# A change to a kernel

A Trainium2 kernel in Tile for eight cores. Each change is traced through the code before it is run; then its result is given, and at the end why.

## The inputs

From the reference program:

~~~python
kernel_name = 'mk_perceiver_d1_seqx_r2_49ff15'
~~~

The reference program's inputs, by name, type and shape, before any split over the cores:

~~~text
x: bfloat16 [1, 512, 512]
ctx_768: bfloat16 [1, 8192, 384]
L0_xattn_Wq: bfloat16 [512, 1024]
L0_xattn_Wk: bfloat16 [384, 1024]
L0_xattn_Wv: bfloat16 [384, 1024]
L0_xattn_Wo: bfloat16 [1024, 512]
L0_xattn_bo: bfloat16 [512]
L0_attn_Wq: bfloat16 [512, 512]
L0_attn_Wk: bfloat16 [512, 512]
L0_attn_Wv: bfloat16 [512, 512]
L0_attn_Wo: bfloat16 [512, 512]
L0_ffn_router_w: bfloat16 [512, 8]
L0_ffn_w_in: bfloat16 [8, 512, 512]
L0_ffn_b_in: bfloat16 [8, 512]
L0_ffn_w_out: bfloat16 [8, 512, 512]
L0_ffn_b_out: bfloat16 [8, 512]
~~~

## The kernel

This version passes the check below.

~~~python
import math
import ml_dtypes
import numpy as np
import concourse.bass as bass
import concourse.tile as tile
from concourse import mybir
BF = mybir.dt.bfloat16
F32 = mybir.dt.float32
ACT = mybir.ActivationFunctionType
ALU = mybir.AluOpType
GROUPS = [list(range(8))]
NC = 8
EPS = 1e-5
BIG = 3.0e38
RLO, RHI = 2.0**-100, 2.0**60
def input_shard_spec():
    ax = ("core_a", "core_b", "hbm")
    return {
        "x": (None, ax, None),
        "ctx_768": (None, ax, None),
        "L0_attn_Wq": (ax, None),
        "L0_attn_Wk": (ax, None),
        "L0_attn_Wv": (ax, None),
        "L0_attn_Wo": (ax, None),
    }
def _tables():
    bf = ml_dtypes.bfloat16
    cst = np.zeros((128, 272), np.float32)
    cst[:, 0:128] = np.eye(128)
    for r in range(8):
        for xx in range(16):
            cst[16 * r + xx, 128 + xx] = 1.0
    cst[:, 144:272] = 1.0
    inv = (1.0 / 10000.0 ** (np.arange(0, 32, 2, dtype=np.float32) / np.float32(32))).astype(np.float32)
    pos = np.arange(512, dtype=np.float32)
    fr = np.outer(pos, inv).astype(np.float32)
    cos, sin = np.cos(fr), np.sin(fr)
    rope = np.zeros((8, 128, 4, 64), np.float32)
    sc = -1.0 / math.sqrt(32.0)
    for d in range(128):
        j = d % 32
        f = j % 16
        sg = -1.0 if j < 16 else 1.0
        for r in range(8):
            p = slice(64 * r, 64 * r + 64)
            rope[r, d, 0] = cos[p, f]
            rope[r, d, 1] = sg * sin[p, f]
            rope[r, d, 2] = cos[p, f] * sc
            rope[r, d, 3] = sg * sin[p, f] * sc
    mask = np.zeros((8, 128, 4, 8, 16), np.float32)
    t, r, xx = np.meshgrid(np.arange(4), np.arange(8), np.arange(16), indexing="ij")
    tok = 64 * r + 16 * t + xx
    for c in range(8):
        for i in range(128):
            mask[c, i] = np.where(tok > 64 * c + i % 64, BIG, 0.0)
    return cst.astype(bf), rope.reshape(8, 128, 256), mask.reshape(8, 128, 512).astype(bf)
class Kernel:
    slow = False
    def __init__(self, tc, ins, outs, tabs):
        self.tc, self.nc, self.ins, self.outs, self.tabs = tc, tc.nc, ins, outs, tabs
    def load(self):
        nc, sp, ins = self.nc, self.sp, self.ins
        cst_d, rope_d, mask_d = self.tabs
        S, A = nc.sync, nc.scalar
        pid = nc.sync.partition_id()
        self.junk = sp.tile([128, 512], BF, name="junk")
        nc.vector.memset(self.junk[:], 0.0)
        self.x0 = sp.tile([64, 512], BF, name="x0")
        S.dma_start(out=self.x0[:], in_=ins["x"][0])
        self.cst = sp.tile([128, 272], BF, name="cst")
        A.dma_start(out=self.cst[:], in_=cst_d[:, :])
        self.ctx = [sp.tile([128, 4, 384], BF, tag=("kall", "cx1")[i], name=f"ctx{i}") for i in range(2)]
        cv = ins["ctx_768"][0].rearrange("(k p) c -> p k c", p=128)
        wqv = ins["L0_xattn_Wq"][:, :].rearrange("(c p) n -> p c n", p=128)
        wkv = ins["L0_xattn_Wk"][:, :].rearrange("(c p) n -> p c n", p=128)
        wvv = ins["L0_xattn_Wv"][:, :].rearrange("(c p) n -> p c n", p=128)
        self.wq = sp.tile([128, 4, 1024], BF, tag="wq", name="wq")
        self.wk = [sp.tile([128, 3, n], BF, name=f"wk{n}") for n in (256, 768)]
        self.wv = [sp.tile([128, 3, n], BF, name=f"wv{n}") for n in (256, 768)]
        A.dma_start(out=self.wq[:, :, 0:512], in_=wqv[:, :, 0:512])
        S.dma_start(out=self.ctx[0][:], in_=cv[:, 0:4, :])
        A.dma_start(out=self.wk[0][:], in_=wkv[:, :, 0:256])
        S.dma_start(out=self.ctx[1][:], in_=cv[:, 4:8, :])
        A.dma_start(out=self.wv[0][:], in_=wvv[:, :, 0:256])
        self.aw = sp.tile([128, 2, 512], BF, name="aw")
        self.bo = sp.tile([64, 512], BF, name="bo")
        self.rope = sp.tile([128, 4, 64], F32, name="rope")
        self.mask = sp.tile([128, 512], BF, name="mask")
        self.wrb = sp.tile([128, 4, 8], BF, name="wrb")
        self.bout = sp.tile([128, 512], BF, name="bout")
        nc.gpsimd.memset(self.bout[:], 0.0)
        self.late = []
        self.late.append((self.wk[1][:], wkv[:, :, 256:1024]))
        self.late.append((self.wv[1][:], wvv[:, :, 256:1024]))
        for k, n in enumerate(("Wq", "Wk", "Wv", "Wo")):
            self.late.append((self.aw[64 * (k % 2) : 64 * (k % 2) + 64, k // 2, :], ins[f"L0_attn_{n}"][:, :]))
        self.late.append((self.wq[:, :, 512:1024], wqv[:, :, 512:1024]))
        self.late.append((self.bo[:], ins["L0_xattn_bo"][:].unsqueeze(0).to_broadcast([64, 512])))
        self.late.append((self.rope[:].rearrange("p a b -> p (a b)"), rope_d[bass.ds(pid, 1), :, :].rearrange("o p f -> (o p) f")))
        self.late.append((self.mask[:], mask_d[bass.ds(pid, 1), :, :].rearrange("o p f -> (o p) f")))
        self.late.append((self.wrb[:], ins["L0_ffn_router_w"][:, :].rearrange("(c p) n -> p c n", p=128)))
        self.late.append((self.bout[0:8, :], ins["L0_ffn_b_out"][:, :]))
        self.wo = sp.tile([128, 8, 512], BF, name="wo")
        self.win = [sp.tile([128, 4, 512], BF, name=f"win{e}") for e in range(8)]
        self.wout = [sp.tile([128, 4, 512], BF, name=f"wout{e}") for e in range(6)]
        wov = ins["L0_xattn_Wo"][:, :].rearrange("(c p) n -> p c n", p=128)
        self.bulk = [(self.wo[:, 0:4, :], wov[:, 0:4, :]), (self.wo[:, 4:8, :], wov[:, 4:8, :])]
        self.bulk += [(self.win[e][:], ins["L0_ffn_w_in"][e].rearrange("(c p) n -> p c n", p=128)) for e in range(8)]
        self.bulk += [(self.wout[e][:], ins["L0_ffn_w_out"][e].rearrange("(c p) n -> p c n", p=128)) for e in range(6)]
        self.ident = self.cst[:, 0:128]
        self.sel = self.cst[:, 128:144]
        self.mhalf = sp.tile([128, 1], F32, name="mhalf")
        nc.gpsimd.memset(self.mhalf[:], -0.5)
        self.id32 = sp.tile([64, 64], F32, name="id32")
        nc.gpsimd.tensor_copy(self.id32[:], self.cst[0:64, 0:64])
        self.wr = sp.tile([128, 4, 8], F32, name="wr")
    def late_weights(self):
        w = self.sp.tile([128, 2, 4, 512], BF, tag="wq", name="wout67")
        for e in (6, 7):
            self.wout.append(w[:, e - 6])
            self.bulk.append((w[:, e - 6], self.ins["L0_ffn_w_out"][e].rearrange("(c p) n -> p c n", p=128)))
    def load_late(self, behind):
        self.bin = self.sp.tile([8, 512], BF, tag="xn", name="bin")
        self.late.append((self.bin[:], self.ins["L0_ffn_b_in"][:, :]))
        for k, (dst, src) in enumerate(self.late):
            d = self.nc.sync.dma_start(out=dst, in_=src)
            self.after(d, behind)
    def load_bulk(self, behind):
        if not self.bulk:
            return
        dst, src = self.bulk.pop(0)
        d = self.nc.sync.dma_start(out=dst, in_=src)
        self.after(d, behind)
    def after(self, late, early):
        if self.slow:
            return
        self.tc.add_manual_dep(late.ins, early.ins.name, mybir.DependencyInfo(mybir.DependencyClass.Sync, mybir.DependencyReason.DATA), reason="paced load")
    def wcol(self, w, c, j):
        return w[0][:, c, 128 * j : 128 * j + 128] if j < 2 else w[1][:, c, 128 * j - 256 : 128 * j - 128]
    def kvbank(self, dt=F32):
        return self.pp.tile([128, 512 if dt is F32 else 1024], dt, tag="kv", name="kvb", bufs=1)
    def sbank(self):
        return self.ps.tile([128, 2, 512], F32, tag="s", name="sb", bufs=3)
    def obank(self):
        return self.pp.tile([128, 512], F32, tag="o", name="ob", bufs=1)
    def bank(self):
        return self.ps.tile([128, 512], F32, tag="b", name="bk", bufs=6)
    def warm(self, n, d):
        for _ in range(n):
            self.nc.tensor.matmul(d, lhsT=self.junk[:, 0:128], rhs=self.junk[:], start=True, stop=True)
    def layernorm(self, src, tag, fp32=False, sb=None, fill=0):
        nc, sp = self.nc, self.sp
        st = sp.tile([64, 6], F32, name=f"st{tag}")
        nc.vector.bn_stats(out=st[:], in_=src)
        if sb is not None:
            nc.scalar.copy(sb, src)
        mv = sp.tile([64, 2], F32, name=f"mv{tag}")
        nc.vector.bn_aggr(out=mv[:], in_=st[:])
        ve = sp.tile([64, 1], F32, name=f"ve{tag}")
        nc.vector.tensor_scalar(ve[:], mv[:, 1:2], EPS, None, ALU.add)
        rs = sp.tile([64, 1], F32, name=f"rs{tag}")
        nc.gpsimd.tensor_tensor(rs[:], ve[:], self.mhalf[0:64, :], op=ALU.pow)
        dt = F32 if fp32 else BF
        xn = sp.tile([64, 512], dt, tag="xf" if fp32 else "xn", name=f"xn{tag}")
        self.ln = nc.vector.tensor_scalar(xn[:], src if sb is None else sb, mv[:, 0:1], rs[:], ALU.subtract, ALU.mult)
        if fill:
            self.warm(fill, self.obank()[:])
        ps = self.obank()[:] if fp32 else self.obank()[:].bitcast(BF)
        ident = self.id32[:] if fp32 else self.ident[0:64, 0:64]
        for c in range(4):
            nc.tensor.transpose(ps[:, 64 * c : 64 * c + 64], xn[:, 128 * c : 128 * c + 128], ident)
        xt = sp.tile([128, 4, 64], BF, name=f"xt{tag}")
        nc.vector.tensor_copy(xt[:].rearrange("p c t -> p (c t)"), ps[:, 0:256])
        if not fp32:
            return xt
        x32 = sp.tile([128, 4, 64], F32, name=f"x32{tag}")
        nc.scalar.copy(x32[:].rearrange("p c t -> p (c t)"), ps[:, 0:256])
        return xt, x32
    def front(self):
        nc, sp = self.nc, self.sp
        self.qm = [sp.tile([128, 256], BF, name=f"qm{h}") for h in range(2)]
        self.qall = [sp.tile([128, 8, 256], BF, tag=f"qall{h}", name=f"qall{h}") for h in range(2)]
        self.xta = self.layernorm(self.x0[:], "a", fill=10)
    def proj_q(self, h, cc):
        nc = self.nc
        ps = self.kvbank()
        for d in range(4):
            for c in range(4):
                nc.tensor.matmul(ps[:, 64 * d : 64 * d + 64], lhsT=self.wq[:, c, 512 * h + 128 * d : 512 * h + 128 * d + 128], rhs=self.xta[:, c, :], start=c == 0, stop=c == 3)
        nc.vector.tensor_copy(self.qm[h][:], ps[:, 0:256])
        inc = cc.remote_dma_broadcast_einops(self.qall[h][:], self.qm[h][:], remote_sem=cc.sems[10 + h], repeat="R p f -> S p R f")
        cc.wait_inc(cc.sems[10 + h], inc, acquire=[self.qall[h][:]])
    def ctx_transpose(self, i):
        nc, sp = self.nc, self.sp
        self.ctxT[i] = sp.tile([128, 3, 512], BF, name=f"ctxT{i}")
        for c in range(3):
            ps = self.sbank()[:].rearrange("p a n -> p (a n)").bitcast(BF)
            for k in range(4):
                nc.tensor.transpose(ps[:, 128 * k : 128 * k + 128], self.ctx[i][:, k, 128 * c : 128 * c + 128], self.ident)
            if c % 2 == 0:
                nc.vector.tensor_copy(self.ctxT[i][:, c, :], ps[:, 0:512])
            else:
                nc.scalar.copy(self.ctxT[i][:, c, :], ps[:, 0:512])
    def weights_exchange(self, cc):
        nc, sp = self.nc, self.sp
        wt = sp.tile([128, 2, 4, 128], BF, name="wtl")
        ps = self.kvbank(BF)
        for g in range(2):
            for c in range(4):
                o = (4 * g + c) * 128
                nc.tensor.transpose(ps[:, o : o + 128], self.aw[:, g, 128 * c : 128 * c + 128], self.ident)
        nc.vector.tensor_copy(wt[:, 0].rearrange("p c o -> p (c o)"), ps[:, 0:512])
        nc.vector.tensor_copy(wt[:, 1].rearrange("p c o -> p (c o)"), ps[:, 512:1024])
        dv = self.wt[:].rearrange("p g c w (r o) -> p g (c w) r o", r=8)
        sv = wt[:].rearrange("p g c (w o) -> p g (c w) o", w=2)
        for h in range(2):
            inc = cc.remote_dma_broadcast_einops(dv[:, h], sv[:, h], remote_sem=cc.sems[8 + h], repeat="R p m o -> S p m R o")
            cc.wait_inc(cc.sems[8 + h], inc, acquire=[self.wt[:, h]])
    def rotated_weights(self, c, u, behind):
        sv = self.wt[:, 0, c].rearrange("p w (h u j) -> p (w h) u j", u=2, j=16)
        dv = self.wrot[:, c].rearrange("p w (h u j) -> p (w h) u j", u=2, j=16)
        self.after(self.nc.vector.tensor_copy(dv[:, :, u, :], sv[:, :, 1 - u, :]), behind)
    def proj_k(self, j, i, ps=None):
        nc = self.nc
        ps = self.kvbank() if ps is None else ps
        for c in range(3):
            nc.tensor.matmul(ps[:], lhsT=self.wcol(self.wk, c, j), rhs=self.ctxT[i][:, c, :], start=c == 0, stop=c == 2)
        self.KT[j, i] = self.sp.tile([128, 512], BF, tag=f"KT{i}", name=f"KT{i}", bufs=2)
        nc.vector.tensor_copy(self.KT[j, i][:], ps[:])
    def proj_v(self, j, i, ps=None):
        nc = self.nc
        ps = self.kvbank() if ps is None else ps
        for k in range(4):
            for c in range(3):
                nc.tensor.matmul(ps[:, 128 * k : 128 * k + 128], lhsT=self.ctxT[i][:, c, 128 * k : 128 * k + 128], rhs=self.wcol(self.wv, c, j), start=c == 0, stop=c == 2)
        self.V[j, i] = self.Vb[i][j % 2]
        nc.vector.tensor_copy(self.V[j, i][:, :, :, 0:64], ps[:].rearrange("p (k a d) -> p k a d", k=4, a=2))
    def alloc_kv(self):
        sp = self.sp
        self.KT, self.V = {}, {}
        self.Vb = [[sp.tile([128, 4, 2, 65], BF, name=f"V{i}{k}") for k in range(2)] for i in range(2)]
        for v in self.Vb[0] + self.Vb[1]:
            self.nc.gpsimd.memset(v[:, :, :, 64:65], 1.0)
        self.recv = [sp.tile([128, 4, 256], BF, name=f"recv{j}") for j in range(8)]
        self.wt = sp.tile([128, 2, 4, 2, 512], BF, tag="wt", name="wtall")
        self.wrot = sp.tile([128, 4, 2, 512], BF, name="wrot")
        self.OT = [sp.tile([128, 64], BF, name=f"OT{j}") for j in range(8)]
    def qk(self, u):
        nc = self.nc
        j, hq, kp = u // 8, (u // 4) % 2, u % 4
        s = self.sbank()
        for i in range(2):
            k = 2 * kp + i
            for a in range(2):
                p = slice(64 * a, 64 * a + 64)
                q = self.qall[j // 4][p, :, 64 * (j % 4) + 32 * hq : 64 * (j % 4) + 32 * hq + 32].rearrange("p r (t x) -> p t r x", t=2)
                nc.tensor.matmul(s[:, a, 256 * i : 256 * i + 256], lhsT=self.KT[j, k // 4][p, 128 * (k % 4) : 128 * (k % 4) + 128], rhs=q, start=True, stop=not self.slow)
            if self.slow:
                self.subtract_max(s, j, hq, i)
        P = self.sp.tile([128, 2, 512], BF, tag="P", name="P", bufs=4)
        self.exps[u] = nc.scalar.activation(out=P[:], in_=s[:], func=ACT.Exp, scale=0.125)
        self.P[u] = P
    def pv(self, u, cc):
        nc = self.nc
        j, hq, kp = u // 8, (u // 4) % 2, u % 4
        if kp == 0:
            self.O = self.obank()
        P, O = self.P.pop(u), self.O
        for i in range(2):
            k = 2 * kp + i
            for a in range(2):
                for t in range(2):
                    o = 65 * (2 * t + a)
                    nc.tensor.matmul(O[:, o : o + 65], lhsT=P[:, a, 256 * i + 128 * t : 256 * i + 128 * t + 128], rhs=self.V[j, k // 4][:, k % 4, a, :], start=(k == 0 and a == 0 and t == 0), stop=(k == 7), skip_group_check=True)
        if kp == 3:
            if hq == 0:
                self.osb = self.sp.tile([128, 4, 4, 64], BF, tag="osb", name="osb", bufs=2)
            osb = self.osb
            ov = O[:, 0:260].rearrange("p (t a f) -> p t a f", t=2, a=2)
            nc.vector.tensor_copy(osb[:, 2 * hq : 2 * hq + 2, 0:2, :], ov[:, :, :, 0:64])
            if u == 63:
                nc.scalar.copy(osb[:, 2 * hq : 2 * hq + 2, 2:4, :], ov[:, :, :, 64:65].to_broadcast([128, 2, 2, 64]))
        if kp == 3 and u < 63:
            lb = self.sp.tile([128, 2, 2, 1], F32, tag="lb", name="lb", bufs=2)
            nc.vector.tensor_copy(lb[:], ov[:, :, :, 64:65])
            nc.vector.tensor_copy(osb[:, 2 * hq : 2 * hq + 2, 2:4, :], lb[:].to_broadcast([128, 2, 2, 64]))
        if kp == 3:
            if hq == 1:
                inc = cc.remote_dma_broadcast_einops(self.recv[j][:], osb[:].rearrange("p t a f -> p t (a f)"), remote_sem=cc.sems[j], rearrange="R (S p) t f -> S (R p) t f")
                cc.wait_inc(cc.sems[j], inc, acquire=[self.recv[j][:]])
    def combine(self, j, bank=None):
        nc = self.nc
        ps = (bank or self.kvbank)()
        r = self.recv[j]
        for g in (1, 0):
            for t in range(4):
                nc.tensor.matmul(ps[:, 64 * g + 16 * t : 64 * g + 16 * t + 16], lhsT=r[:, t, 128 * g : 128 * g + 128], rhs=self.sel, start=True, stop=True)
        rinv = self.sp.tile([128, 64], F32, tag="rinv", name="rinv", bufs=2)
        cb = self.sp.tile([128, 128], F32, tag="comb", name="comb")
        nc.vector.tensor_copy(cb[:], ps[:, 0:128])
        nc.vector.reciprocal(rinv[:], cb[:, 64:128])
        nc.vector.tensor_tensor(self.OT[j][:], cb[:, 0:64], rinv[:], op=ALU.mult)
        self.in_range(j, rinv)
    def in_range(self, j, rinv):
        if self.slow:
            return
        g = self.nc.gpsimd
        if j == 0:
            self.ok = self.sp.tile([128, 64], F32, name="ok")
            g.memset(self.ok[:], 1.0)
        for k, (lim, op) in enumerate(((RLO, ALU.is_ge), (RHI, ALU.is_le))):
            c = self.sp.tile([128, 64], F32, tag=f"rc{k}", name=f"rc{k}")
            g.tensor_scalar(c[:], rinv[:], lim, None, op)
            g.tensor_tensor(self.ok[:], self.ok[:], c[:], op=ALU.mult)
    def cross(self):
        nc, tc = self.nc, self.tc
        self.exps, self.P = {}, {}
        self.ctxT = [None, None]
        shared = [r[:] for r in self.recv] + [self.wt[:]] + [q[:] for q in self.qall] + ([self.mall[:]] if self.slow else [])
        with tc.collective(replica_groups=GROUPS, shared_outs=shared, sems=13) as cc:
            self.proj_q(0, cc)
            self.ctx_transpose(0)
            if self.slow:
                self.load_late(None)
                self.ctx_transpose(1)
                self.proj_q(1, cc)
                self.late_weights()
                self.max_pass(cc)
            self.proj_k(0, 0)
            if not self.slow:
                self.ctx_transpose(1)
            self.qk(0)
            self.proj_k(0, 1, self.obank()[:])
            if not self.slow:
                self.load_late(self.exps[0])
            self.proj_v(0, 0)
            for s in range(32):
                j, r = s // 4, s % 4
                for u in (2 * s + 1, 2 * s + 2):
                    if u < 64:
                        self.qk(u)
                if r % 2:
                    self.between(s, cc)
                if s > 0:
                    self.pv(2 * s - 1, cc)
                if r % 2:
                    self.pv(2 * s, cc)
                    self.project(j, r)
                else:
                    self.project(j, r)
                    self.pv(2 * s, cc)
                if s == 10:
                    self.after(nc.vector.tensor_copy(self.wr[:], self.wrb[:]), self.exps[20])
                if 17 <= s < 25:
                    self.rotated_weights((s - 17) // 2, (s - 17) % 2, self.exps[2 * s])
                if s >= 6:
                    self.load_bulk(self.exps[2 * s])
            self.pv(63, cc)
            self.wo_mm(5)
            self.wo_mm(6)
            self.warm(6, self.sbank()[:, 0, :])
    def between(self, s, cc):
        nc = self.nc
        j, r = s // 4, s % 4
        if s == 3:
            self.weights_exchange(cc)
        if s == 5 and not self.slow:
            self.proj_q(1, cc)
            self.late_weights()
        if s == 9:
            ps = self.kvbank(BF)
            for d in range(4):
                nc.tensor.transpose(ps[:, 8 * d : 8 * d + 8], self.bin[:, 128 * d : 128 * d + 128], self.ident[0:8, 0:8])
            self.binT = self.sp.tile([128, 32], F32, name="binT")
            nc.vector.tensor_copy(self.binT[:].rearrange("p (e d) -> p e d", d=4), ps[:, 0:32].rearrange("p (d e) -> p e d", e=8))
        if 1 < j < 7 and r == 3:
            self.combine(j - 2)
        if s == 29:
            self.combine(5)
        if s == 31:
            self.combine(6, lambda: self.sbank()[:, 0, :])
    def project(self, j, r):
        if r == 0:
            self.proj_v(j, 1)
        elif j < 7:
            (self.proj_v if r == 3 else self.proj_k)(j + 1, r == 2)
        else:
            if r == 1:
                self.wops = self.kvbank()
                self.residual()
            for m in ((), (0, 1), (2, 3), (4,))[r]:
                self.wo_mm(m)
    def residual(self):
        for b in (self.x0, self.bo):
            self.nc.tensor.matmul(self.wops[0:64, :], lhsT=self.ident[0:64, 0:64], rhs=b[:], start=b is self.x0, stop=False)
    def wo_mm(self, m):
        self.nc.tensor.matmul(self.wops[0:64, :], lhsT=self.OT[m][:], rhs=self.wo[:, m, :], start=False, stop=m == 7)
    def combine7(self):
        nc = self.nc
        ps = self.obank()
        r = self.recv[7]
        for g in (1, 0):
            for t in range(4):
                nc.tensor.matmul(ps[:, 64 * g + 16 * t : 64 * g + 16 * t + 16], lhsT=r[:, t, 128 * g : 128 * g + 128], rhs=self.sel, start=True, stop=True)
        self.warm(3, self.bank()[:])
        rinv = self.sp.tile([128, 64], F32, tag="rinv", name="rinv", bufs=2)
        nc.vector.reciprocal(rinv[:], ps[:, 64:128])
        nc.vector.tensor_tensor(self.OT[7][:], ps[:, 0:64], rinv[:], op=ALU.mult)
        self.in_range(7, rinv)
        self.wo_mm(7)
        self.x1 = self.sp.tile([64, 512], F32, tag="x1", name="x1")
    def all_in_range(self):
        nc = self.nc
        if self.slow:
            return
        self.f = self.bank()
        nc.tensor.matmul(self.f[0:1, 0:8], lhsT=self.cst[:, 144:145], rhs=self.kall[:, :, 256], start=True, stop=True)
    def need_redo(self):
        nc = self.nc
        if self.slow:
            return
        fm = self.sp.tile([1, 1], F32, name="fm")
        nc.vector.tensor_reduce(out=fm[:], in_=self.f[0:1, 0:8], axis=mybir.AxisListType.X, op=ALU.min)
        nc.vector.tensor_scalar(self.redo[:], fm[:], 127.5, None, ALU.is_lt)
    def self_attn(self, cc):
        nc, sp, tc = self.nc, self.sp, self.tc
        kall, vall = self.kall, self.vall
        xt = self.layernorm(self.wops[0:64, :], "b", sb=self.x1[:], fill=8)
        wt, wr = self.wt, self.wrot
        kx = sp.tile([128, 258], BF, name="kx")
        qk = [sp.tile([128, 4, 64], BF, name="qk0")[:], kx[:, 0:256].rearrange("p (c i) -> p c i", c=4)]
        if not self.slow:
            okm = sp.tile([128, 2], F32, name="okm")
            self.after(nc.vector.tensor_reduce(out=okm[:, 0:1], in_=self.ok[:], axis=mybir.AxisListType.X, op=ALU.min), self.ln)
            nc.gpsimd.tensor_copy(kx[:, 256:258], okm[:, 0:1].to_broadcast([128, 2]))
        else:
            nc.gpsimd.memset(kx[:, 256:258], 1.0)
        def proj(u):
            ts = []
            for g, w in ((0, wt[:, 0]), (1, wr)):
                s = self.bank()
                t = sp.tile([128, 4, 64], F32, tag=f"rt{g}", name=f"rt{g}")
                for d in range(4):
                    for c in range(4):
                        nc.tensor.matmul(s[:, 64 * d : 64 * d + 64], lhsT=w[:, c, u, 128 * d : 128 * d + 128], rhs=xt[:, c, :], start=c == 0, stop=c == 3)
                tab = self.rope[:, (2 if u == 0 else 0) + g, :].unsqueeze(1).to_broadcast([128, 4, 64])
                nc.vector.tensor_tensor(t[:], s[:, 0:256].rearrange("p (c i) -> p c i", c=4), tab, op=ALU.mult)
                ts.append(t)
            nc.vector.tensor_tensor(qk[u], ts[0][:], ts[1][:], op=ALU.add)
        proj(1)
        self.xhl = sp.tile([64, 2, 512], BF, tag="xf", name="xhl")
        self.after(nc.gpsimd.tensor_copy(self.xhl[:, 0, :], self.x1[:]), self.ln)
        nc.gpsimd.tensor_tensor(self.xhl[:, 1, :], self.x1[:], self.xhl[:, 0, :], op=ALU.subtract)
        inc = cc.remote_dma_broadcast_einops(kall[:], kx[:], remote_sem=cc.sems[0], repeat="R p f -> S p R f")
        proj(0)
        ps = self.bank()
        for c in range(4):
            nc.tensor.matmul(ps[0:64, :], lhsT=xt[:, c, :], rhs=wt[:, 1, c, 0, :], start=c == 0, stop=c == 3)
        vs = sp.tile([64, 512], BF, tag="vs", name="vs")
        nc.scalar.copy(vs[:], ps[0:64, :])
        inc2 = cc.remote_dma_broadcast_einops(vall[:], vs[:], remote_sem=cc.sems[1], repeat="R (t x) f -> S (R x) t f", sizes={"t": 4})
        cc.wait_inc(cc.sems[0], inc, acquire=[kall[:]])
        cc.wait_inc(cc.sems[1], inc2, acquire=[vall[:]])
        O = self.obank()
        L = sp.tile([128, 8], F32, name="L")
        R = sp.tile([128, 8], F32, name="R")
        on = sp.tile([128, 2, 4, 32], BF, name="on")
        S, PT, PP = {}, {}, {}
        def score(a, bs=(0, 1)):
            p = slice(32 * a, 32 * a + 32)
            for b in bs:
                s = S[2 * a + b] = self.kvbank() if 2 * a + b == 6 else self.bank()
                for u in range(2):
                    c = 2 * b + u
                    kk = kall[p, :, 64 * c : 64 * c + 64].rearrange("p r (t x) -> p t r x", t=4)
                    nc.tensor.matmul(s[64 * u : 64 * u + 64, :], lhsT=qk[0][p, c, :], rhs=kk, start=True, stop=True)
        def soft(n):
            s = S[n][:]
            m = sp.tile([128, 1], F32, tag="am", name="am", bufs=4)
            nc.vector.tensor_tensor_reduce(out=s, in0=s, in1=self.mask[:], scale=1.0, scalar=BIG, op0=ALU.add, op1=ALU.min, accum_out=m[:])
            PP[n] = sp.tile([128, 512], BF, tag="P", name="AP", bufs=4)
            nc.scalar.activation(out=PP[n][:], in_=s, func=ACT.Exp, scale=-1.0, bias=m[:], accum_out=L[:, n : n + 1])
        def trans(n):
            pt = S[n][:].bitcast(BF)
            for t in range(4):
                nc.tensor.transpose(pt[:, 128 * t : 128 * t + 128], PP[n][:, 128 * t : 128 * t + 128], self.ident)
            PT[n] = sp.tile([128, 512], BF, tag="APT", name="APT", bufs=4)
            if n in (2, 3):
                nc.scalar.copy(PT[n][:], pt[:, 0:512])
            else:
                nc.vector.tensor_copy(PT[n][:], pt[:, 0:512])
        def pv(n):
            a, b = n // 2, n % 2
            v = vall[:].rearrange("p t (b u a d) -> p t b u a d", b=2, u=2, a=4)
            for t in range(4):
                o = O[:, 64 * n : 64 * n + 64] if n < 6 else O2[:, 64 * n - 384 : 64 * n - 320]
                nc.tensor.matmul(o, lhsT=PT[n][:, 128 * t : 128 * t + 128], rhs=v[:, t, b, :, a, :], start=t == 0, stop=t == 3)
        def norm(lo, hi):
            nc.vector.reciprocal(R[:, 2 * lo : 2 * hi], L[:, 2 * lo : 2 * hi])
            ov = (O if lo == 0 else O2)[:].rearrange("p (a b f) -> p b a f", a=4, b=2)
            rv = R[:].rearrange("p (a b) -> p b a", b=2)
            for u in range(2):
                p = slice(64 * u, 64 * u + 64)
                nc.vector.tensor_tensor(on[p, :, lo:hi, :], ov[p, :, 0 : hi - lo, 32 * u : 32 * u + 32], rv[p, :, lo:hi].unsqueeze(3).to_broadcast([64, 2, hi - lo, 32]), op=ALU.mult)
        self.warm(2, O[:])
        for a in range(3):
            score(a)
        score(3, (0,))
        self.warm(5, O[:])
        for n in range(4):
            soft(n)
        trans(0)
        self.warm(1, O[:])
        soft(4)
        trans(1)
        self.warm(1, O[:])
        soft(5)
        trans(2)
        score(3, (1,))
        pv(0)
        soft(6)
        x2p = self.x2p = self.bank()
        self.warm(1, x2p[:])
        trans(3)
        pv(1)
        soft(7)
        nc.tensor.matmul(x2p[0:64, :], lhsT=self.ident[0:64, 0:64], rhs=self.xhl[:, 0, :], start=True, stop=False)
        trans(4)
        pv(2)
        nc.tensor.matmul(x2p[0:64, :], lhsT=self.ident[0:64, 0:64], rhs=self.xhl[:, 1, :], start=False, stop=False)
        trans(5)
        W = self.bank()
        self.warm(1, W[:])
        pv(3)
        trans(6)
        pv(4)
        self.warm(1, W[:])
        trans(7)
        pv(5)
        O2 = self.bank()
        pv(6)
        self.warm(1, W[:])
        pv(7)
        self.warm(2, W[:])
        norm(0, 3)
        norm(3, 4)
        pt = self.bank()[:].bitcast(BF)
        for b in range(2):
            nc.tensor.transpose(pt[:, 128 * b : 128 * b + 128], on[:, b].rearrange("p a d -> p (a d)"), self.ident)
        onT = sp.tile([128, 4, 64], BF, name="onT")
        nc.vector.tensor_copy(onT[:].rearrange("p c i -> p (c i)"), pt[:, 0:256])
        for c in range(4):
            nc.tensor.matmul(x2p[0:64, :], lhsT=onT[:, c, :], rhs=wt[:, 1, c, 1, :], start=False, stop=c == 3)
        self.x2 = sp.tile([64, 512], F32, tag="xb", name="x2")
    def moe(self):
        nc, sp, tc = self.nc, self.sp, self.tc
        xt, x32 = self.layernorm(self.x2p[0:64, :], "c", fp32=True, sb=self.x2[:], fill=8)
        lg = self.kvbank()
        H = [self.bank() for b in range(4)]
        self.expert_in(0, xt, H[0][:], (0,))
        for c in range(4):
            nc.tensor.matmul(lg[0:64, 0:8], lhsT=x32[:, c, :], rhs=self.wr[:, c, :], start=c == 0, stop=c == 3)
        self.all_in_range()
        top = sp.tile([64, 8], F32, name="top")
        nc.vector.max(out=top[:], in_=lg[0:64, 0:8])
        nm = sp.tile([64, 1], F32, name="nm")
        nc.vector.tensor_scalar(nm[:], top[:, 0:1], -1.0, None, ALU.mult)
        ex = sp.tile([64, 8], F32, name="ex")
        es = sp.tile([64, 1], F32, name="es")
        nc.scalar.activation(out=ex[:], in_=lg[0:64, 0:8], func=ACT.Exp, bias=nm[:], accum_out=es[:])
        mk = sp.tile([64, 8], F32, name="mk")
        nc.vector.scalar_tensor_tensor(out=mk[:], in0=lg[0:64, 0:8], scalar=top[:, 1:2], in1=ex[:], op0=ALU.is_ge, op1=ALU.mult)
        er = sp.tile([64, 1], F32, name="er")
        nc.vector.reciprocal(er[:], es[:])
        gate = sp.tile([64, 8], BF, name="gate")
        nc.vector.tensor_scalar(gate[:], mk[:], er[:], None, ALU.mult)
        self.expert_in(0, xt, H[0][:], (1,))
        self.need_redo()
        hgs = [self.expert_act(0, H[0][:])]
        self.expert_in(1, xt, H[1][:])
        hgs.append(self.expert_act(1, H[1][:]))
        G = self.obank()
        for e in range(8):
            nc.tensor.matmul(G[:, 64 * e : 64 * e + 64], lhsT=gate[:, e : e + 1].to_broadcast([64, 128]), rhs=self.ident[0:64, 0:64], start=True, stop=True)
        gt = self.bank()
        nc.tensor.matmul(gt[0:8, 0:64], lhsT=gate[:], rhs=self.ident[0:64, 0:64], start=True, stop=True)
        Gs = sp.tile([128, 8, 64], BF, name="Gs")
        nc.vector.tensor_copy(Gs[:].rearrange("p e i -> p (e i)"), G[:])
        gts = sp.tile([128, 64], BF, name="gts")
        nc.gpsimd.memset(gts[:], 0.0)
        nc.vector.tensor_copy(gts[0:8, :], gt[0:8, 0:64])
        for b in (2, 3):
            self.expert_in(b, xt, H[b][:])
            self.expert_gate(b - 2, hgs[b - 2], Gs)
            hgs.append(self.expert_act(b, H[b][:]))
        for b in (2, 3):
            self.expert_gate(b, hgs[b], Gs)
        Y = [self.kvbank(), self.obank()]
        zs = [slice(256 * z, 256 * z + 256) for z in range(2)]
        for z in range(2):
            nc.tensor.matmul(Y[z][0:64, 0:256], lhsT=gts[:], rhs=self.bout[:, zs[z]], start=True, stop=False, skip_group_check=True)
        oall = self.oall
        ob = [sp.tile([64, 256], BF, name=f"ob{z}") for z in range(2)]
        with tc.collective(replica_groups=GROUPS, shared_outs=[o[:] for o in oall], sems=2) as cc:
            for z in range(2):
                for b in range(4):
                    for u in range(2):
                        e = 2 * b + u
                        for d in range(4):
                            h = d % 2
                            nc.tensor.matmul(Y[z][64 * h : 64 * h + 64, 0:256], lhsT=hgs[b][:, u, d, :], rhs=self.wout[e][:, d, zs[z]], start=(h == 1 and e == 0 and d == 1), stop=(e == 7 and d >= 2), skip_group_check=True)
                yh = sp.tile([64, 256], F32, tag=f"rt{z}", name="yh")
                nc.vector.tensor_tensor(yh[:], Y[z][64:128, 0:256], self.x2[:, zs[z]], op=ALU.add)
                nc.vector.tensor_tensor(ob[z][:], Y[z][0:64, 0:256], yh[:], op=ALU.add)
                inc = cc.remote_dma_broadcast_einops(oall[z][:], ob[z][:], remote_sem=cc.sems[z], repeat="R p f -> S p R f")
                cc.wait_inc(cc.sems[z], inc, acquire=[oall[z][:]])
                eng = nc.sync if z == 0 else nc.scalar
                eng.dma_start(out=self.outs[0][0].rearrange("(r p) f -> p r f", r=8)[:, :, zs[z]], in_=oall[z][:])
    def expert_in(self, b, xt, H, us=(0, 1)):
        nc = self.nc
        for u in us:
            e = 2 * b + u
            for d in range(4):
                o = H[:, 256 * u + 64 * d : 256 * u + 64 * d + 64]
                for c in range(4):
                    nc.tensor.matmul(o, lhsT=self.win[e][:, c, 128 * d : 128 * d + 128], rhs=xt[:, c, :], start=c == 0, stop=c == 3)
    def expert_act(self, b, H):
        nc = self.nc
        bias = self.binT[:, 8 * b : 8 * b + 8].unsqueeze(2).to_broadcast([128, 8, 64])
        h = H.rearrange("p (f i) -> p f i", i=64)
        nc.vector.tensor_tensor(h, h, bias, op=ALU.add)
        hg = self.sp.tile([128, 2, 4, 64], BF, tag="P", name="hg", bufs=4)
        nc.scalar.activation(out=hg[:].rearrange("p e d i -> p (e d i)"), in_=H, func=ACT.Gelu_apprx_tanh)
        return hg
    def expert_gate(self, b, hg, Gs):
        for u in range(2):
            self.nc.vector.tensor_tensor(hg[:, u], hg[:, u], Gs[:, 2 * b + u, :].unsqueeze(1).to_broadcast([128, 4, 64]), op=ALU.mult)
    def run(self):
        tc = self.tc
        with tc.sbuf_pool(name="sb", bufs=1) as self.sp, tc.psum_pool(name="ps", bufs=1) as self.pp, tc.manual_schedule(engines={mybir.EngineType.PE, mybir.EngineType.Activation, mybir.EngineType.DVE}):
            self.load()
            self.alloc_kv()
            with tc.psum_pool(name="ps2", bufs=1) as self.ps:
                self.front()
                self.cross()
            with tc.psum_pool(name="ps3", bufs=1) as self.ps:
                self.kall = self.sp.tile([128, 8, 258], BF, tag="kall", name="kall")
                self.vall = self.sp.tile([128, 4, 512], BF, tag="cx1", name="vall")
                self.oall = [self.sp.tile([64, 8, 256], BF, tag=f"qall{z}", name=f"oall{z}") for z in range(2)]
                with tc.collective(replica_groups=GROUPS, shared_outs=[self.kall[:], self.vall[:]], sems=2) as cc:
                    self.combine7()
                    self.self_attn(cc)
                self.moe()
class MaxKernel(Kernel):
    slow = True
    def alloc_kv(self):
        super().alloc_kv()
        self.mall = self.sp.tile([128, 8, 64], BF, tag="vs", name="mall")
    def max_pass(self, cc):
        nc, sp = self.nc, self.sp
        mx = sp.tile([128, 4, 16], BF, name="mx")
        for j in range(8):
            for i in range(2):
                self.proj_k(j, i)
            q2 = sp.tile([128, 4, 8, 16], BF, tag="osb", name="q2", bufs=2)
            for t in range(4):
                nc.vector.tensor_copy(q2[:, t], self.qall[j // 4][:, :, 64 * (j % 4) + 16 * t : 64 * (j % 4) + 16 * t + 16])
            for t in range(4):
                for a in range(2):
                    p = slice(64 * a, 64 * a + 64)
                    s = self.sbank()
                    for i in range(2):
                        nc.tensor.matmul(s[:, i, :], lhsT=q2[p, t].rearrange("p r x -> p (r x)"), rhs=self.KT[j, i][p, :], start=True, stop=True)
                    nc.vector.tensor_reduce(out=mx[:, t, 2 * j + a : 2 * j + a + 1], in_=s[:], axis=mybir.AxisListType.XY, op=ALU.max)
        inc = cc.remote_dma_broadcast_einops(self.mall[:], mx[:].rearrange("p t h -> p (t h)"), remote_sem=cc.sems[12], repeat="R p f -> S p R f")
        cc.wait_inc(cc.sems[12], inc, acquire=[self.mall[:]])
        gm = sp.tile([128, 64], F32, tag="rc0", name="gm")
        nc.vector.tensor_reduce(out=gm[:], in_=self.mall[:].rearrange("p r f -> p f r"), axis=mybir.AxisListType.X, op=ALU.max)
        gn = sp.tile([128, 64], BF, name="gn")
        nc.vector.tensor_scalar(gn[:], gm[:], -1.0, None, ALU.mult)
        ps = self.kvbank(BF)
        nc.tensor.transpose(ps[0:64, 0:128], gn[:], self.ident)
        self.neg = sp.tile([128, 128], BF, name="neg")
        nc.gpsimd.memset(self.neg[:], 0.0)
        nc.vector.tensor_copy(self.neg[0:64, :], ps[0:64, 0:128])
    def subtract_max(self, s, j, hq, i):
        for a in range(2):
            for t in range(2):
                o = 256 * i + 128 * t
                r = 16 * (2 * hq + t) + 2 * j + a
                self.nc.tensor.matmul(s[:, a, o : o + 128], lhsT=self.ident[:, r : r + 1].to_broadcast([128, 128]), rhs=self.neg[:], start=False, stop=t == 1)
def kernel(tc: tile.TileContext, ins: dict, outs: list) -> None:
    nc = tc.nc
    tabs = [nc.inline_tensor(v, name=f"tab{i}") for i, v in enumerate(_tables())]
    with tc.sbuf_pool(name="flag", bufs=1) as fp:
        redo = fp.tile([1, 1], mybir.dt.int32, name="redo")
        k = Kernel(tc, ins, outs, tabs)
        k.redo = redo
        k.run()
        flag = nc.values_load(redo[0:1, 0:1], min_val=0, max_val=1)
        with tc.If(flag > 0):
            MaxKernel(tc, ins, outs, tabs).run()
~~~

## The check

Each version is built for the chip and then run in the instruction-level simulator with its race detector on. The run must end, and the outputs must be finite and agree with the reference within bounds. A version can fail by a data race, a semaphore race, a deadlock, NaN or inf, wrong values, a read of memory that it has not written, or a refusal by the build. The simulator fills memory that was never written with NaN and refuses most reads of bytes that still belong to an earlier tile. Tile gives a tile its slot at its first write; tiles of one tag take their slots in the order in which the code first writes them, while other ready work may be reordered; a deadlock over slots is found when the kernel is built.

## Change 1, to the kernel above

~~~diff
--- before.py
+++ after.py
@@ -227,19 +227,22 @@
             nc.tensor.matmul(ps[:], lhsT=self.wcol(self.wk, c, j), rhs=self.ctxT[i][:, c, :], start=c == 0, stop=c == 2)
         self.KT[j, i] = self.sp.tile([128, 512], BF, tag=f"KT{i}", name=f"KT{i}", bufs=2)
         nc.vector.tensor_copy(self.KT[j, i][:], ps[:])
-    def proj_v(self, j, i, ps=None):
+    def proj_v(self, j, kp, ps=None):
         nc = self.nc
         ps = self.kvbank() if ps is None else ps
-        for k in range(4):
+        w, o = (self.wv[0], 0) if j == 0 else (self.wv[1], 128 * j - 256)
+        for i in range(2):
+            k = 2 * kp + i
             for c in range(3):
-                nc.tensor.matmul(ps[:, 128 * k : 128 * k + 128], lhsT=self.ctxT[i][:, c, 128 * k : 128 * k + 128], rhs=self.wcol(self.wv, c, j), start=c == 0, stop=c == 2)
-        self.V[j, i] = self.Vb[i][j % 2]
-        nc.vector.tensor_copy(self.V[j, i][:, :, :, 0:64], ps[:].rearrange("p (k a d) -> p k a d", k=4, a=2))
+                nc.tensor.matmul(ps[:, 256 * i : 256 * i + 256], lhsT=self.ctxT[k // 4][:, c, 128 * (k % 4) : 128 * (k % 4) + 128], rhs=w[:, c, o : o + 256], start=c == 0, stop=c == 2)
+        pv = ps[:].rearrange("p (k g a d) -> p g k a d", k=2, g=2, a=2)
+        for g in range(2):
+            nc.vector.tensor_copy(self.V[g][kp][:, :, :, 0:64], pv[:, g])
     def alloc_kv(self):
         sp = self.sp
-        self.KT, self.V = {}, {}
-        self.Vb = [[sp.tile([128, 4, 2, 65], BF, name=f"V{i}{k}") for k in range(2)] for i in range(2)]
-        for v in self.Vb[0] + self.Vb[1]:
+        self.KT = {}
+        self.V = [[sp.tile([128, 2, 2, 65], BF, name=f"V{g}{k}") for k in range(4)] for g in range(2)]
+        for v in self.V[0] + self.V[1]:
             self.nc.gpsimd.memset(v[:, :, :, 64:65], 1.0)
         self.recv = [sp.tile([128, 4, 256], BF, name=f"recv{j}") for j in range(8)]
         self.wt = sp.tile([128, 2, 4, 2, 512], BF, tag="wt", name="wtall")
@@ -271,7 +274,7 @@
             for a in range(2):
                 for t in range(2):
                     o = 65 * (2 * t + a)
-                    nc.tensor.matmul(O[:, o : o + 65], lhsT=P[:, a, 256 * i + 128 * t : 256 * i + 128 * t + 128], rhs=self.V[j, k // 4][:, k % 4, a, :], start=(k == 0 and a == 0 and t == 0), stop=(k == 7), skip_group_check=True)
+                    nc.tensor.matmul(O[:, o : o + 65], lhsT=P[:, a, 256 * i + 128 * t : 256 * i + 128 * t + 128], rhs=self.V[j % 2][kp][:, i, a, :], start=(k == 0 and a == 0 and t == 0), stop=(k == 7), skip_group_check=True)
         if kp == 3:
             if hq == 0:
                 self.osb = self.sp.tile([128, 4, 4, 64], BF, tag="osb", name="osb", bufs=2)
@@ -341,14 +344,17 @@
                         self.qk(u)
                 if r % 2:
                     self.between(s, cc)
+                if s == 1:
+                    self.pv(0, cc)
                 if s > 0:
                     self.pv(2 * s - 1, cc)
-                if r % 2:
+                if s != 1 and (r % 2 or s % 8 == 6):
                     self.pv(2 * s, cc)
-                    self.project(j, r)
+                    self.project(s)
                 else:
-                    self.project(j, r)
-                    self.pv(2 * s, cc)
+                    self.project(s)
+                    if s > 0:
+                        self.pv(2 * s, cc)
                 if s == 10:
                     self.after(nc.vector.tensor_copy(self.wr[:], self.wrb[:]), self.exps[20])
                 if 17 <= s < 25:
@@ -379,17 +385,24 @@
             self.combine(5)
         if s == 31:
             self.combine(6, lambda: self.sbank()[:, 0, :])
-    def project(self, j, r):
-        if r == 0:
-            self.proj_v(j, 1)
-        elif j < 7:
-            (self.proj_v if r == 3 else self.proj_k)(j + 1, r == 2)
-        else:
-            if r == 1:
+    def project(self, s):
+        t = s % 8
+        j = 2 * (s // 8)
+        if s >= 28:
+            if s == 29:
                 self.wops = self.kvbank()
                 self.residual()
-            for m in ((), (0, 1), (2, 3), (4,))[r]:
+            for m in ((), (0, 1), (2, 3), (4,))[s - 28]:
                 self.wo_mm(m)
+        elif s == 0:
+            self.proj_v(0, 1, self.obank()[:])
+            self.proj_v(0, 2)
+        elif s == 1:
+            self.proj_v(0, 3)
+        elif t >= 6 or t < 2:
+            self.proj_v(j + 2 * (t >= 6), (t + 2) % 8)
+        elif j + 1 + (t >= 4) < 8:
+            self.proj_k(j + 1 + (t >= 4), t % 2)
     def residual(self):
         for b in (self.x0, self.bo):
             self.nc.tensor.matmul(self.wops[0:64, :], lhsT=self.ident[0:64, 0:64], rhs=b[:], start=b is self.x0, stop=False)
~~~

### Trace

1. The diff, in order.
 - `proj_v(self, j, kp, ps=None)`: builds two 128-key chunks for two head pairs in one `kv` (or passed) bank. Its weights come from `wv[0]` or `wv[1]`, 256 columns wide.
 - `alloc_kv`: `Vb` goes, and `self.V` becomes 2 x 4 tiles of `[128, 2, 2, 65]`.
 - `pv`: the operand becomes `self.V[j % 2][kp][:, i, a, :]`.
 - `cross`: `pv(0)` moves to s=1, and the order of `pv(2 * s)` and `project` changes at s=1 and s%8==6.
 - `project(s)`: a new table of `proj_v`, `proj_k` and `wo_mm`. It touches tags `kv`, `o`, `KT0`, `KT1`.

2. Weight columns. j takes 0, 2, 4, 6. For j=0, `wv[0][:, c, 0:256]`. For j=2 the offset is 0 in `wv[1]`, which starts at global column 256 = 128*2. For j=6 the range is 512:768, the end of the 768-wide tile. Chunk k = 2*kp+i picks `ctxT[k // 4]`, columns `128 * (k % 4)`; kp=3 gives k=6,7, hence `ctxT[1]` columns 256:512. All are in bounds.

3. Bank use. Each i writes 256 fp32 columns, 1 KiB, so both fill one 2 KiB bank. Does the `start` of i=1 spoil i=0? The Trainium skill's PSUM page says a first matmul clears the written-bits of the whole bank but not the data; i=0 has its last accumulation (c=2) before i=1 begins, so nothing remains to be added there. Matmuls complete in program order.

4. The copy. `"p (k g a d) -> p g k a d"` has 2*2*2*64 = 512 columns. Group g is head pair j+g, a its head, and k the chunk. Source `[128, 2, 2, 64]` matches destination `V[g][kp][:, :, :, 0:64]`. VectorE reads fp32 from PSUM and writes bf16 to SBUF, which is legal. Column 64 is written by `memset(v[:, :, :, 64:65], 1.0)` over all eight tiles and never overwritten. Eight tiles of 520 bytes equal the old four of 1040, so growth is padding at most. Names V00 to V13 are distinct.

5. Opening trips. Before the loop `proj_v(0, 0)` now means j=0, kp=0.
 - s=0: qk(1), qk(2); no pv; `proj_v(0, 1, self.obank()[:])`, `proj_v(0, 2)`.
 - s=1: qk(3), qk(4); pv(0), pv(1); the condition is false, so `proj_v(0, 3)` and then pv(2).
 - s=2: qk(5), qk(6); pv(3); `proj_k(1, 0)`; pv(4).
 pv(0..3) read kp 0..3, each written earlier in the code. Chunks k=4..7 need `ctxT[1]`, made by `ctx_transpose(1)` before the loop on both the fast and slow paths.

6. Can the `o` slot jam? Its order is `proj_k(0, 1)`, `proj_v(0, 1)`, then `self.O` in pv(0). Each earlier tile is finished by a DVE copy issued before pv(0), and no copy waits on pv(0). The `kv` order is K(0,0), V kp 0, kp 2, kp 3, each ended by its copies. Both chains advance.

7. P has `bufs=4`, and pv(0) now comes after qk(4), so P0 to P4 are asked for at once. Does this deadlock? The exp of u=4 on ScalarE needs P0's slot, released by pv(0) on PE. PE's path to pv(0) is qk(3) and qk(4), whose `s` banks (3 buffers) are freed by exp(0) and exp(1). pv(0) further needs V[0][0], V[1][0] only for odd pairs, and the `o` bank, all from DVE copies but for column 64 of V, which the `memset` on `gpsimd` writes. None of these waits for exp(4). A slot is given at the first write, which is that exp, and PE, ScalarE and DVE have separate streams. ScalarE therefore stalls until pv(0) has read P0, then goes on. From s=2 on, qk(5) and qk(6) make P3..P6 live, four again.

8. V has one copy per (parity, kp). `proj_v(J+2, kp)` must fall after pv(8J+12+kp) and before pv(8J+16+kp). With s=4J+t:
 - t=6, kp=0: `s % 8 == 6` puts pv(2s)=pv(8J+12) before `project`.
 - t=7, kp=1: pv(8J+13), pv(8J+14) come first.
 - next t=0, kp=2: pv(8J+15) precedes it and pv(8J+16) follows, reading kp=0.
 - next t=1, kp=3: pv(8J+17), pv(8J+18) precede it; pv(8J+19) is in the next trip.
 Example: s=6 does pv(11), pv(12), then `proj_v(2, 0)`; s=9 does pv(17), pv(18), then `proj_v(2, 3)`, with pv(19) at s=10. Overwrites follow the old reads in code order, so Tile orders the DVE copy after the PE reads.

9. K. t=2..5 write KT[J+1,0], KT[J+1,1], KT[J+2,0], KT[J+2,1]. qk(8J+8) is issued at t=3 and reads KT0 from t=2; qk(8J+10) at t=4 reads KT1 from t=3. qk(8J+16) at t=7 reads KT0 from t=4.
 The old calls passed the bool `r == 2`, so tags were `KTTrue`/`KTFalse` beside `KT0`/`KT1`; now all K tiles share two slots per half. Does that jam? KT[J+2,0] at t=4 takes KT[J,0]'s slot, last read by qk(8J+5), issued at t=2. KT[J+2,1] at t=5 takes KT[J,1]'s, last read by qk(8J+7) at t=3. KT[J+1,0] at t=2 takes KT[J-1,0]'s, long done. Two slots suffice and space falls.

10. End. J=6 gives s=24 `proj_v(6, 2)`, s=25 `proj_v(6, 3)`, s=26, 27 `proj_k(7, 0)` and `(7, 1)`. s=22, 23 wrote kp 0, 1. s=28 does nothing; s=29 takes `wops` after `combine(5)` in `between`; s=30, 31 do wo_mm 2, 3, 4. No later `kvbank` request arises in `cross`, since `combine(6)` uses `sbank`. At s=30 pv(60) merely precedes the wo matmuls.

11. Late weights. `wk[1]` is first read at s=2 and `wv[1]` at s=6, both after `load_late` in code. `max_pass` uses only `KT` by int keys. No reader of `Vb` or of `self.V[j, i]` remains. Remote semaphores and `cc` calls are untouched.

12. Forecast: every V and K tile is written before its reads and overwritten only after the last old one. The riskiest new access is the exp of qk(4) into P0's slot, closed by `if s == 1: self.pv(0, cc)`, which waits for nothing behind that exp. The version should pass.

Verdict before the run: it passes the check (chance of passing: 86 in 100).

### Result

The version passed the check.

## Why change 1 passed

A near version read memory that it had not written, or went out of bounds:

~~~text
concourse.bass_interp.WorkerFailure: Worker process crashed during simulation: 1 (exit code 1), 2 (exit code 1), 3 (exit code 1), 4 (exit code 1), 5 (exit code 1), 6 (exit code 1), 7 (exit code 1), 8 (exit code 1)
Worker 1 raised RuntimeError: Attempt to read data for sbuf tensor V02_155 (id: 43) accessed memory that's partially uninitialized
(The other workers' errors are in this exception's `raised`, and on stderr.)
~~~

From that version to this one:

~~~diff
--- before.py
+++ after.py
@@ -228,7 +228,7 @@
         self.KT[j, i] = self.sp.tile([128, 512], BF, tag=f"KT{i}", name=f"KT{i}", bufs=2)
         nc.vector.tensor_copy(self.KT[j, i][:], ps[:])
-    def proj_v(self, j, kp):
-        nc = self.nc
-        ps = self.kvbank()
+    def proj_v(self, j, kp, ps=None):
+        nc = self.nc
+        ps = self.kvbank() if ps is None else ps
         w, o = (self.wv[0], 0) if j == 0 else (self.wv[1], 128 * j - 256)
         for i in range(2):
@@ -345,12 +345,15 @@
                 if r % 2:
                     self.between(s, cc)
+                if s == 1:
+                    self.pv(0, cc)
                 if s > 0:
                     self.pv(2 * s - 1, cc)
-                if r % 2:
+                if s != 1 and (r % 2 or s % 8 == 6):
                     self.pv(2 * s, cc)
                     self.project(s)
                 else:
                     self.project(s)
-                    self.pv(2 * s, cc)
+                    if s > 0:
+                        self.pv(2 * s, cc)
                 if s == 10:
                     self.after(nc.vector.tensor_copy(self.wr[:], self.wrb[:]), self.exps[20])
@@ -392,8 +395,9 @@
             for m in ((), (0, 1), (2, 3), (4,))[s - 28]:
                 self.wo_mm(m)
-        elif s < 3:
-            self.proj_v(0, s + 1)
-            if s == 2:
-                self.proj_k(1, 0)
+        elif s == 0:
+            self.proj_v(0, 1, self.obank()[:])
+            self.proj_v(0, 2)
+        elif s == 1:
+            self.proj_v(0, 3)
         elif t >= 6 or t < 2:
             self.proj_v(j + 2 * (t >= 6), (t + 2) % 8)
~~~

The easiest place to break was the start of the loop, where the V chunks of pair 0 are projected just ahead of `pv`. `pv(2)` reads `V[0][2]`, the tile named V02.

In the near version `elif s < 3:` runs `self.proj_v(0, s + 1)`, so chunk pair 2 is projected at s=1. There `if r % 2:` puts `self.pv(2 * s, cc)`, which is `pv(2)`, before `self.project(s)`. Only column 64 had been written, by the `memset` in `alloc_kv`; columns 0 to 63 had not. This fits the message: V02, "partially uninitialized". The checker's rule on unwritten bytes decides it.

The passing version runs `self.proj_v(0, 2)` at s=0, and `s != 1 and` places `project(1)` before `pv(2)`. `pv(0)`, moved to s=1, follows the `obank` use by `proj_v(0, 1, self.obank()[:])`, so that one-slot bank is drained before `self.O` takes it.

`s % 8 == 6` covers the other end. In the near version `proj_v(2, 0)` at s=6 precedes `pv(12)` and replaces pair 1's values in `V[1][0]`, likely giving wrong values (not run, since the read fault stops it first). Now `pv(12)` precedes it.

On a chip. No chip run of this version is shown, and a pass in the simulator leaves that open.

The trace in hindsight. The forecast was right. Step 5 decided it: `pv(2)` comes after both `proj_v(0, 2)` and `proj_v(0, 3)`. Step 8 closed the overwriting end at s%8==6.

Step 11 is false in "`wk[1]` is first read at s=2". `proj_k(1, 0)` runs there with j=1, and `wcol` takes `w[0]` for `j < 2`. On the fast path the first read is `proj_k(2, 0)` at s=4; on the slow path `max_pass` reads it before the loop. Both still follow `load_late`, so the conclusion stands.

The result settles the doubts of steps 6, 7 and 9 about slots for the build: no deadlock over `o`, `P` or `KT`. Step 12 named the `P` slot as the riskiest access, while the near version broke on the V read that step 5 had closed.

To carry over. When a projection is cut into smaller pieces spread over loop trips, list for each piece the trip and the place within it of its write, its first read and the last read of the values it replaces, above all in the first trips and where branch order differs by parity.
